# A change to a kernel

A Trainium2 kernel in raw Bass. Each change is traced through the code before it is run; then its result is given, and at the end why.

## The inputs

From the reference program:

~~~python
kernel_name = 'mk_decoder_postln_d1_seqx_r4_bd1d26'
~~~

The reference program's inputs, by name, type and shape:

~~~text
x: float32 [16, 256, 256]
ctx_1024: float32 [16, 256, 256]
L0_attn_wq: float32 [256, 256]
L0_attn_bq: float32 [256]
L0_attn_wk: float32 [256, 256]
L0_attn_bk: float32 [256]
L0_attn_wv: float32 [256, 256]
L0_attn_bv: float32 [256]
L0_attn_wo: float32 [256, 256]
L0_attn_bo: float32 [256]
L0_attn_w1: float32 [16, 256]
L0_attn_b1: float32 [256]
L0_attn_w2: float32 [256, 16]
L0_attn_b2: float32 [16]
L0_attn_hadamard: float32 [8, 8]
L0_attn_rot: float32 [16, 8, 3]
L0_xattn_wq1: float32 [16, 16, 16]
L0_xattn_wk1: float32 [16, 16, 16]
L0_xattn_wq2: float32 [16, 16, 16]
L0_xattn_wk2: float32 [16, 16, 16]
L0_xattn_wv: float32 [16, 16, 16]
L0_xattn_wo: float32 [256, 256]
L0_xattn_gain: float32 []
L0_ffn_router_w: float32 [256, 4]
L0_ffn_router_b: float32 [4]
L0_ffn_load_balancer: float32 [4]
L0_ffn_sw_w1: float32 [256, 1024]
L0_ffn_sw_w3: float32 [256, 1024]
L0_ffn_sw_w2: float32 [1024, 256]
L0_ffn_me_eq_w: float32 [256, 256]
L0_ffn_me_eq_b: float32 [256]
L0_ffn_me_wv: float32 [256, 256]
L0_ffn_me_bv: float32 [256]
L0_ffn_me_wo: float32 [256, 256]
L0_ffn_me_bo: float32 [256]
L0_ffn_me_c1w: float32 [256, 512]
L0_ffn_me_c1b: float32 [512]
L0_ffn_me_c2w: float32 [512, 256]
L0_ffn_me_c2b: float32 [256]
L0_ffn_ce_syn_w: float32 [256, 256]
L0_ffn_ce_syn_b: float32 [256]
L0_ffn_ce_wv: float32 [256, 256]
L0_ffn_ce_bv: float32 [256]
L0_ffn_ce_wo: float32 [256, 256]
L0_ffn_ce_bo: float32 [256]
L0_ffn_ce_n1g: float32 [256]
L0_ffn_ce_n1b: float32 [256]
L0_ffn_ce_f1w: float32 [256, 512]
L0_ffn_ce_f1b: float32 [512]
L0_ffn_ce_f2w: float32 [512, 256]
L0_ffn_ce_f2b: float32 [256]
L0_ffn_ce_n2g: float32 [256]
L0_ffn_ce_n2b: float32 [256]
L0_ffn_ce_gen_w: float32 [256, 256]
L0_ffn_ce_gen_b: float32 [256]
L0_ffn_ml_w1: float32 [256, 1024]
L0_ffn_ml_b1: float32 [1024]
L0_ffn_ml_w2: float32 [1024, 256]
L0_ffn_ml_b2: float32 [256]
~~~

## The kernel

This version passes the check below. Parts that the changes do not touch are left out, as marked.

~~~python
from contextlib import ExitStack
from concourse import mybir
F32 = mybir.dt.float32
F32R = mybir.dt.float32r
ALU = mybir.AluOpType
ACT = mybir.ActivationFunctionType
AX = mybir.AxisListType
NP = 8
TOK = 512
EPS = 1e-5
SPARE = 163840
TWO_PI = 6.283185307179586
CONST = {}
def const_columns():
    at = 0
# ... lines 16 to 24 left out
        self.at = {}
    def wait_ge(self, sem, count):
        if count > self.at.get(sem.name, 0):
            self.e.wait_ge(sem, count)
            self.at[sem.name] = count
# ... lines 30 to 50 left out
class Place:
    def __init__(self, M, at):
        self.M, self.at = M, at
    def __call__(self, name, shape, dt=F32):
        size = 4
        for n in shape[1:]:
            size *= n
        with ExitStack() as here:
            if self.at:
                self.M.sbt(here, f"below_{name}", [128, self.at // 4])
            t = self.M.sbt(here, name, shape, dt)
        self.at += (size + 31) // 32 * 32
        return t
def due(step, first, every, count):
    k, r = divmod(step - first, every)
    return k if r == 0 and 0 <= k < count else None
def f32(ap):
    return ap.bitcast(F32)
def mm(e, o, l, r, start, stop):
    return e.matmul(o, l, r, start=start, stop=stop, skip_group_check=True)
def mm3(e, o, lh, ll, rh, rl, first, last):
    mm(e, o, lh, rh, first, False)
    mm(e, o, lh, rl, False, False)
    return mm(e, o, ll, rh, False, last)
def dma(e, o, i, sem):
    e.dma_start(o, i).then_inc(sem, 16)
class Mem:
    def __init__(self, nc, ctx, a, out):
        self.nc, self.ctx, self.a, self.out = nc, ctx, a, out
        self.PP = [ctx.enter_context(nc.psum_tensor(f"ps{i}", [128, 2, 512], F32)) for i in range(4)]
        self.P = [self.PP[i // 2][:, i % 2, :] for i in range(8)]
# ... lines 82 to 86 left out
        self.cols = Place(self, 41472)("cols", [128, 20])
        self.BC = Place(self, 46272)("BC", [128, 3, 256])
        self.Wme = Place(self, 4096)("W_me", [128, 2, 2, 512], F32R)
        self.Wce = Place(self, SPARE)("W_ce", [128, 2, 2, 260], F32R)
# ... lines 91 to 102 left out
        at, n = CONST[name]
# ... lines 104 to 114 left out
def phase_a(M):
    nc, a, P, PP, X1, C, ident, nhalf = M.nc, M.a, M.P, M.PP, M.X1, M.C, M.ident, M.nhalf
    NIT = 2 * NP
    NJ = 4 * NIT
    put = Place(M, 0)
# ... lines 120 to 123 left out
    QS1 = Place(M, SPARE)("QS1", [128, 2, 3, TOK], F32R)
# ... lines 125 to 162 left out
    M.spare = SPARE
# ... lines 164 to 230 left out
    def sync(e, first, step):
# ... lines 232 to 236 left out
        def stack(n, c):
            i = n % 3
            w.wait_ge(dve_qs, 4 * n + 2 * c + 2)
            w.wait_ge(pe_w1, 16 * (n - 2))
            w.wait_ge(pool_hi, 2 * n + c + 1)
            for h in range(8):
                dma(e, f32(ST[i][64 * c:64 * c + 48, h, :]), f32(tile(n)[16 * h:16 * h + 16, c, :, :]), d_st[i][c])
# ... lines 244 to 264 left out
        for c in range(2):
            stack(1, c)
        for J in PERIODS:
# ... lines 268 to 289 left out
            if pr is not None:
                stack(*pr)
# ... lines 292 to 297 left out
    def tensor(e, first, step):
# ... lines 299 to 309 left out
        def means(m, free):
# ... lines 311 to 313 left out
            for c in range(2):
                for k in range(2):
                    t = mm(e, P[6][:, 4 * c:4 * c + 4], wvo[:, 0, k, 128 * c:128 * c + 128], XS[:, k, :], c == 0 and k == 0, k == 1)
            t.then_inc(pe_mv, 1)
            return dve_mm, 2 * m + 1
        def means2(m, free):
            w.wait_ge(dve_mm, 2 * m + 2)
            w.wait_ge(*free)
            for k in range(2):
                for b in range(4):
                    t = mm(e, P[6][32 * b:32 * b + 32, 0:256], MM[:, k, b, :], wvo[:, 1, k, :], k == 0, k == 1)
            t.then_inc(pe_mb, 1)
            return dve_mb, m + 1
        def w1(s):
# ... lines 328 to 336 left out
            for c in range(2):
                t = mm(e, P[2 * b + c][:, :], w1s[64 * c:64 * c + 48, 128 * half:128 * half + 128], ST[n % 3][64 * c:64 * c + 48, q, :], True, True)
            t.then_inc(pe_w1, 1)
        def w2(j, free):
# ... lines 341 to 343 left out
            for half in range(2):
                for k in range(4):
                    t = mm(e, P[6][32 * k:32 * k + 32, :], w2p[:, half, :], H1[(4 * j + 2 * half + k // 2) % 8][:, k % 2, :], half == 0, half == 1)
            t.then_inc(pe_w2, 1)
            return dve_ee, j + 1
        def combine_pairs(n, free):
# ... lines 350 to 355 left out
            for g in range(4):
                o = P[7][32 * g:32 * g + 32, :]
                if p < 4:
                    mm(e, o, cs[:, 0, 4 * g + p, :], EE[:, g, :], True, False)
                else:
                    t = mm(e, o, C[:, at:at + 32], EE[:, g, :], True, True)
            if p < 4:
                for half in range(2):
                    for g in range(4):
                        t = mm(e, P[7][32 * g:32 * g + 32, 256 * half:256 * half + 256], cs[:, 1, 4 * g + p, :],
# ... lines 366 to 368 left out
        def norms(n, free):
            w.wait_ge(act_sq, n + 1)
            w.wait_ge(*free)
            for b in range(2):
                t = mm(e, P[7][32 * b:32 * b + 16, 0:256], M.const("hones"), SQ[:, 256 * b:256 * b + 256], True, True)
            t.then_inc(pe_qq, 1)
            return (dve_sm, n // 2 + 1) if n % 2 else (dve_km, n // 2 + 1)
        def attend(p):
# ... lines 377 to 380 left out
            for v in range(2):
                for u in range(2):
                    r = 64 * (p % 2) + 32 * u
                    t = mm(e, P[6 + u][:, 256 * v:256 * v + 256], TA[r:r + 32, 128 * v:128 * v + 128], MB[r:r + 32, :], v == 0, True)
# ... lines 385 to 392 left out
        for h in range(2):
            mm(e, P[4][:, 32 * h:32 * h + 32], w2T[:, 0, 128 * h:128 * h + 128], hri[:, 0, 0:32], h == 0, False)
            mm(e, P[4][:, 32 * h:32 * h + 32], w2T[:, 1, 128 * h:128 * h + 128], hri[:, 1, 0:32], False, True)
        mm(e, P[5][:, 0:1], hri[:, 0, :], b2c[:, 0:1], True, False)
        mm(e, P[5][:, 0:1], hri[:, 1, :], b2c[:, 1:2], False, True).then_inc(pe_fold, 1)
# ... lines 398 to 469 left out
    def vector(e, first, step):
        w = Passed(e)
        seq = Chain(w, dve_seq)
        def split_x(p, k):
# ... lines 474 to 477 left out
            elif k == 1:
                w.wait_ge(dve_x, 2 * p + 1)
                e.tensor_tensor(XH[p % 2][:, :, 1, :], XT[:, :, :], f32(XH[p % 2][:, :, 0, :]), ALU.subtract).then_inc(dve_x, 1)
            else:
# ... lines 482 to 484 left out
                e.tensor_reduce(XS[:, :, q:q + 2], XT[:, :, :].rearrange("q c (b t) -> q c b t", b=2), AX.X, ALU.add).then_inc(dve_xs, 1)
        def attended(p):
            w.wait_ge(pe_att, p + 1)
            w.wait_ge(d_xm, 16 * (p + 1))
            for u in range(2):
                x1 = X1[:, 4 * p + 2 * u:4 * p + 2 * u + 2, :]
                e.tensor_tensor(x1, P[6 + u][:, :].rearrange("q (v n) -> q v n", v=2), XM[:, 2 * u:2 * u + 2, :], ALU.add).then_inc(dve_x1, 1)
        def project(n, c, b):
# ... lines 493 to 498 left out
            e.tensor_scalar(QS[:, c, 0, :], P[b][:, :], bias, None, ALU.add).then_inc(dve_qs, 1)
            w.wait_ge(dve_qs, 4 * n + 2 * c + 1)
            e.scalar_tensor_tensor(out=QS[:, c, 1, :], in0=P[b][:, :], scalar=bias, in1=f32(QS[:, c, 0, :]),
                                   op0=ALU.add, op1=ALU.subtract).then_inc(dve_qs, 1)
        def angles():
            w.wait_ge(d_rot, 16)
            e.tensor_scalar(ang[:, 0, :], rot[:, :], 0.5, TWO_PI / 4, ALU.mult, ALU.add)
# ... lines 506 to 513 left out
            seq.done(e.scalar_tensor_tensor(out=ang[:, :, :], in0=angf[:, :, :], scalar=-TWO_PI, in1=ang[:, :, :], op0=ALU.mult, op1=ALU.add))
            for sign, op in ((-1.0, ALU.is_gt), (1.0, ALU.is_lt)):
# ... lines 516 to 518 left out
                seq.done(e.tensor_tensor(ang[:, :, :], ang[:, :, :], neg[:, :, :], ALU.add))
# ... lines 520 to 538 left out
        e.scalar_tensor_tensor(out=w1s[:, :], in0=f32(w1h[:, :]), scalar=lom[:, 0:1], in1=w1r[:, :], op0=ALU.mult, op1=ALU.add).then_inc(dve_w1s, 1)
# ... lines 540 to 554 left out
        for J in PERIODS:
            for j in ((J - 2,) if J < NJ else (J - 2, J - 1) if J == NJ else ()):
# ... lines 557 to 560 left out
                e.tensor_scalar(EE[:, j % 4, :], P[6][:, :], b2p[:, 0:1], None, ALU.add).then_inc(dve_ee, 1)
# ... lines 562 to 565 left out
            if m is not None:
                w.wait_ge(pe_mv, m + 1)
                e.tensor_scalar(MV[:, 0, :], P[6][:, 0:4], 1.0 / 256, bqk[:, 2, 0:1], ALU.mult, ALU.add)
                e.tensor_scalar(MV[:, 1, :], P[6][:, 4:8], 1.0 / 256, bqk[:, 2, 1:2], ALU.mult, ALU.add).then_inc(dve_mm, 1)
# ... lines 570 to 589 left out
            if m is not None:
# ... lines 591 to 593 left out
                e.tensor_tensor(MB[:, :], P[6][:, 0:256], BO[:, :], ALU.add).then_inc(dve_mb, 1)
# ... lines 595 to 636 left out
    def gpsimd(e, first, step):
# ... lines 638 to 649 left out
        for J in PERIODS:
# ... lines 651 to 654 left out
            if p is not None:
# ... lines 656 to 658 left out
                one.done(e.tensor_scalar(RS[:, :], AG[:, :, 1], EPS, None, ALU.add), pool_seq)
# ... lines 660 to 665 left out
    ends = {"xs": (dve_xs, NP), "stack": [(d_st[0][c], 128 * 5) for c in range(2)], "nrm": dve_nrm, "w1": pe_w1, "w2": (pe_w2, NJ),
# ... lines 667 to 669 left out
NU = 4 * NP
NB = 2 * NP
NS = 8 * NU
LAST_STEP = NS + 51
def phase_b(M, a_end):
    nc, a, P, PP, X1, ident, nhalf = M.nc, M.a, M.P, M.PP, M.X1, M.ident, M.nhalf
    put = Place(M, 0)
# ... lines 677 to 690 left out
    PR = put("PR", [128, 2, 16, 16])
    OC = put("OC", [128, 2, 8, 16])
    OQ = put("OQ", [128, 16, 16])
    VT = [VT0, put("VT1", [128, 4, 16, 32])]
    ones = put("ones_b", [4, 2, TOK], F32R)
    NR0 = put("NR0", [32, 256], F32R)
    OH = put("OH", [128, 2, 2, 2, 2, 128], F32R)
    ON = Place(M, 156928)("ON", [128, 2, 128])
    put = Place(M, M.spare)
    CR = put("CR", [128, 2, TOK])
    put.at = M.spare + 4160
    bd = put("bd", [128, 5, 2, 128])
    wor = put("wor", [128, 2, 256])
    put.at = M.spare + 4160
    QT = [put("QT0", [128, 4, 2, 256], F32R), QT1]
    NM = [put(f"NM{i}", [128, 2, 2, 2, 4]) for i in range(2)]
    NS2 = [put(f"NS2_{i}", [128, 8, 2, 4], F32R) for i in range(2)]
    NR = [NR0, put("NR1", [32, 256], F32R)]
    ngain = put("ngain", [128, 1])
    gains = put("gains", [128, 1])
    kones = put("kones_b", [4, 2])
    ZR = put("ZR", [128, 2, 4, 2])
    VM = put("VM", [128, 16])
    VR = put("VR", [128, 16])
# ... lines 715 to 721 stand in the diff
    T = {}
    n = 0
    for name, wd in (("me_c1w", 512), ("me_woT", 256), ("ce_wvT", 256), ("ce_wo", 256), ("me_wvT", 256),
                     ("me_eqT", 256), ("ce_synT", 256), ("router_w", 4), ("ce_gen_w", 256), ("ce_f1w", 512)):
        T[name] = FB[:, n:n + 2 * wd].rearrange("p (k n) -> p k n", k=2)
        n += 2 * wd
    R1, R2 = [FB[:, n + 1024 * i:n + 1024 * i + 1024].rearrange("p (k n) -> p k n", k=2) for i in range(2)]
# ... lines 729 to 736 stand in the diff
    d_ones = M.sem("b_ones")
    d_cr = M.sem("b_cr")
    d_ld = [[M.sem(f"b_ld{i}_{h}") for h in range(4)] for i in range(2)]
    d_mr = [M.sem(f"b_mr{i}") for i in range(2)]
    d_T = M.sem("b_T")
    d_V = M.sem("b_V")
    pe_g = M.sem("b_pe_g")
    pe_k = M.sem("b_pe_k")
    pe_x = M.sem("b_pe_x")
    pe_v = M.sem("b_pe_v")
    pe_max = M.sem("b_pe_max")
    pe_rows = M.sem("b_pe_rows")
    pe_st = M.sem("b_pe_st")
    pe_pv = M.sem("b_pe_pv")
    pe_o = M.sem("b_pe_o")
    pe_n = M.sem("b_pe_n")
    pe_out = M.sem("b_pe_out")
    pe_fold = M.sem("b_pe_fold")
    act_g = M.sem("b_act_g")
    act_k = M.sem("b_act_k")
    act_x = M.sem("b_act_x")
    act_vt = M.sem("b_act_vt")
    act_nr = M.sem("b_act_nr")
    act_ex = M.sem("b_act_ex")
# ... lines 761 to 774 left out
    dve_fold = M.sem("b_dve_fold")
# ... lines 776 to 784 left out
    def after(w, *names):
        for name in names:
            if name == "stack":
                for end in a_end[name]:
                    w.wait_ge(*end)
            else:
                w.wait_ge(*a_end[name])
    def after_stack(w, n):
        w.wait_ge(a_end["w1"], 16 * (n + 1))
    def k_due(s):
        for m in range(2):
            B = due(s, 8 * m - 37, 16, NB)
            if B is not None:
                return B, m
        return None
    def x_due(s):
        return due(s, -41, 16, NB)
    def v_due(s):
        for i, at in enumerate((-17, -7, -3, -1)):
            p = due(s, at, 32, NP)
            if p is not None and (p > 1 or i):
                return p, i
        for p, at in enumerate((-11, 23)):
            if s == at:
                return p, 0
        return None
# ... lines 811 to 819 stand in the diff
            u = due(s, 5 + 4 * f, 8, NU)
            if u is not None:
                return u, f
        return None
    def values_due(s):
        return due(s, 2, 2, 4 * NU)
    def rows_due(s):
        return due(s, -5, 8, NU)
# ... lines 828 to 834 stand in the diff
            w.wait_ge(pool_c, 4 * p)
            dma(e, CR[:, :, :], ctxT[:, :, p * TOK:(p + 1) * TOK], d_cr)
        def ones_rows(i):
            w.wait_ge(dve_w, 5)
            if i:
                after(w, "w2")
            else:
                after_stack(w, 14)
            for g in range(2):
                dma(e, f32(KT[i][64 * g + 48:64 * g + 52, :, :, :]).rearrange("r i m t -> r i (m t)"),
                    f32(ones[:, :, :]).rearrange("r m t -> r (m t)").unsqueeze(1).to_broadcast([4, 4, 1024]), d_ones)
        def load(B, i):
            p, c = B // 2, B % 2
            if B == 0:
                after_stack(w, 14)
                w.wait_ge(dve_w, 4)
                w.wait_ge(pe_g, 1)
            if B == 1:
                after(w, "w2")
            w.wait_ge(pool_ks, 2 * B + 2)
            w.wait_ge(dve_ks, 2 * B + 2)
            w.wait_ge(pe_st, 16 * (B - 2) + 8 + 2 * i + 2)
            k, q = KT[B % 2], QT[B % 2]
            for g in range(2):
# ... lines 859 to 870 left out
        def load_fold():
# ... lines 872 to 875 left out
            for name in T:
                dma(e, T[name], a[name].rearrange("(c p) n -> p c n", c=2), d_T)
            w.wait_ge(d_ones, 80)
            for o, name in ((vb, "vb"), (vc, "vc"), (v2, "v2"), (br[:, :, :], "br"), (cols[:, :], "cols")):
                dma(e, o, a[name], d_V)
            dma(e, BC[:, 0, :], a["BC"][:, 0, :], d_V)
        def first(i):
            if i == 0:
                load_ctx(0)
            elif i == 1:
# ... lines 886 to 889 left out
        def step(s):
# ... lines 891 to 900 left out
            for i, at in enumerate((-16, -6)):
                if s == at:
                    ones_rows(i)
            if s == NS - 28:
                load_fold()
        return first, step
    def tensor(e):
# ... lines 908 to 935 left out
        def maxima(s):
            u, i, qc = s // 8, s % 8 // 2, s % 2
# ... lines 938 to 942 left out
            for g in range(2):
                t = mm(e, PP[qc][:, g, :].rearrange("p (m n) -> p m n", m=2), q[64 * g:64 * g + 48, i, b, 128 * qc:128 * qc + 128],
                       k[64 * g:64 * g + 48, i, :, 256 * b:256 * b + 256], True, True)
            t.then_inc(pe_max, 1)
        def rows(u):
            w.wait_ge(dve_ns, 2 * u + 2)
            w.wait_ge(*free[6])
            for qc in range(2):
                t = e.transpose(low[0:32, 128 * qc:128 * qc + 128], f32(NS2[u % 2][:, 4 * qc:4 * qc + 4, :, :]).rearrange("p g l n -> p (g l n)"), ident)
            t.then_inc(pe_rows, 1)
            free[6] = (act_nr, u + 1)
        def scores(s):
# ... lines 955 to 960 left out
            for kc in range(2):
                for g in range(2):
                    t = mm(e, P[4 + g][:, 256 * kc:256 * kc + 256], k[64 * g:64 * g + 52, i, m, 256 * b + 128 * kc:256 * b + 128 * kc + 128],
                           q[64 * g:64 * g + 52, i, b, :], kc == 0, True)
            t.then_inc(pe_st, 1)
        def values(v):
# ... lines 967 to 972 left out
            for kc in range(2):
                for g in range(2):
                    for m in range(2):
                        j = 2 * g + m
                        t = mm(e, P[6][32 * j:32 * j + 32, 0:256], VT[p % 2][:, 2 * b + kc, 8 * c + 2 * i + g, :],
                               PX[(2 * v + m) % 3][:, g, kc, :], kc == 0, kc == 1)
            t.then_inc(pe_pv, 1)
            free[6] = (act_ot, v + 1)
        def turn_o(u, f):
            w.wait_ge(act_ot, 4 * u + 2 * f + 2)
            w.wait_ge(*free[7])
            for qc in range(2):
                for i in range(2):
                    t = e.transpose(P[7][:, 256 * qc + 128 * i:256 * qc + 128 * i + 128], OT[f][:, i, 128 * qc:128 * qc + 128], ident)
            t.then_inc(pe_o, 1)
            free[7] = (dve_pr, 2 * u + f + 1)
        def turn_n(u):
            w.wait_ge(pool_on, u + 1)
            w.wait_ge(*free[7])
            for qc in range(2):
                t = e.transpose(P[7][:, 128 * qc:128 * qc + 128], ON[:, qc, :], ident)
            t.then_inc(pe_n, 1)
            free[7] = (dve_oh, u + 1)
        def output(p, b, qc):
            w.wait_ge(dve_oh, 4 * p + 3 + b)
            w.wait_ge(dve_w, 4)
            w.wait_ge(*free[6])
            for c in range(2):
                t = mm3(e, low, OH[:, b, c, 0, qc, :], OH[:, b, c, 1, qc, :], wo[:, c, 0, :], wo[:, c, 1, :], c == 0, c == 1)
# ... lines 1002 to 1009 stand in the diff
            w.wait_ge(dve_red, NS)
            w.wait_ge(dve_fold, f - 1)
            if f < 12 and PRODUCTS[f // 2]:
                dst, left, right, n, there = PRODUCTS[f // 2]
                c = f % 2
                w.wait_ge(dve_fold, there)
                for k in range(2):
                    t = mm(e, P[b][:, 0:n], left[:, k, 128 * c:128 * c + 128], right[:, k, :], k == 0, k == 1)
            elif f == 8:
                for v, m in ((0, RI), (1, T["ce_wo"])):
                    for k in range(2):
                        t = mm(e, P[b][:, 0:256], vc[:, v, k, :], m[:, k, :], v == 0 and k == 0, v == 1 and k == 1)
# ... lines 1022 to 1033 stand in the diff
            w.wait_ge(*free[6])
            for m in range(2):
                for c in range(2):
                    t = mm(e, P[6][:, 128 * (2 * m + c):128 * (2 * m + c) + 128], bd[:, 2 * m + 1, c, :], bd[:, 2 * m, c, :], m == 0 and c == 0, True)
            t.then_inc(pe_g, 1)
            free[6] = (dve_g, 1)
        def step(s):
            if 0 <= s + LEAD < NS:
                maxima(s + LEAD)
            if 0 <= s < NS:
                scores(s)
            v = values_due(s)
            if v is not None:
                values(v)
            u = rows_due(s)
            if u is not None:
                rows(u)
            o = turn_o_due(s)
            if o is not None:
                turn_o(*o)
            u = turn_n_due(s)
            if u is not None:
                turn_n(u)
            k = k_due(s)
# ... lines 1058 to 1072 left out
    def scalar(e):
# ... lines 1074 to 1076 left out
        def first():
            after(w, "xs", "stack")
# ... lines 1079 to 1090 left out
        def step(s):
# ... lines 1092 to 1137 left out
            if 0 <= s < NS:
# ... lines 1139 to 1143 left out
    def vector(e):
# ... lines 1145 to 1149 left out
        def first():
            after(w, "stack")
# ... lines 1152 to 1158 left out
            e.scalar_tensor_tensor(out=gains[:, :], in0=M.const("second"), scalar=ngain[:, 0:1], in1=M.const("others"),
                                   op0=ALU.mult, op1=ALU.add).then_inc(dve_gain, 1)
            w.wait_ge(d_w, 32)
            w4 = bd[:, 4, :, :].rearrange("p c (h e) -> p (c h) e", e=16)
            seq.done(e.tensor_reduce(VM[:, :], w4, AX.X, ALU.add))
# ... lines 1164 to 1171 left out
        def step(s):
            o = out_due(s - 1)
            if o is not None:
                p, b, qc = o
                tile = 4 * p + 2 * b + qc
                w.wait_ge(pe_out, tile + 1)
                e.tensor_tensor(X1[:, tile, :], X1[:, tile, :], low, ALU.add).then_inc(dve_x2, 1)
# ... lines 1179 to 1189 left out
            if 0 <= t < NS:
                u, i, qc = t // 8, t % 8 // 2, t % 2
                w.wait_ge(pe_max, t + 1)
                e.tensor_reduce(NM[u % 2][:, qc, :, :, i], PP[qc][:, :, :].rearrange("p g (m k) -> p g m k", m=2),
# ... lines 1194 to 1202 left out
            if u is not None:
                w.wait_ge(act_oq, u + 1)
                w.wait_ge(pool_on, u)
                e.tensor_reduce(VR[:, :], OQ[:, :, :], AX.X, ALU.add).then_inc(dve_vr, 1)
# ... lines 1207 to 1211 left out
            if s == -45:
                after_stack(w, 13)
                e.tensor_copy(wo[:, :, 0, :], wor[:, :, :]).then_inc(dve_w, 1)
                w.wait_ge(dve_w, 3)
                e.tensor_tensor(wo[:, :, 1, :], wor[:, :, :], f32(wo[:, :, 0, :]), ALU.subtract).then_inc(dve_w, 1)
            if s == -26:
                w.wait_ge(d_ones, 16)
                e.tensor_copy(ones[:, :, :], kones[:, :].unsqueeze(2).to_broadcast([4, 2, TOK])).then_inc(dve_w, 1)
            u = turn_n_due(s - 1)
            if u is not None:
                c, b = u // 2 % 2, u % 2
                w.wait_ge(act_oh, u + 1)
                e.tensor_tensor(OH[:, b, c, 1, :, :], low7.rearrange("p (q t) -> p q t", q=2), f32(OH[:, b, c, 0, :, :]), ALU.subtract).then_inc(dve_oh, 1)
            for v in range(4):
                p = due(s, 57 + 2 * v, 32, NP)
                if p is not None:
                    w.wait_ge(dve_x2, 4 * p + 4)
                    seq.done(e.bn_stats(BN[:, v, :], X1[:, 4 * p + v, :]))
            p = due(s, 65, 32, NP)
            if p is not None:
                seq.wait()
                w.wait_ge(pool_nrm, p)
                for v in range(4):
                    t = e.bn_aggr(AG[:, v, :], BN[:, v, :])
# ... lines 1236 to 1242 stand in the diff
                    router = T["router_w"][:, c, :]
                    w.wait_ge(pool_c, 4 * NP)
                    e.tensor_copy(Wce[:, 0, c, 256:260], router)
                    seq.done(e.tensor_copy(Wce[:, 0, c, 0:256], o[:, 0:256]))
                    seq.wait()
                    e.tensor_tensor(Wce[:, 1, c, 256:260], router, f32(Wce[:, 0, c, 256:260]), ALU.subtract)
                    t = e.tensor_tensor(Wce[:, 1, c, 0:256], o[:, 0:256], f32(Wce[:, 0, c, 0:256]), ALU.subtract)
                elif 10 <= f < 12:
                    c = f % 2
                    seq.done(e.tensor_copy(Wme[:, 0, c, :], o))
                    seq.wait()
                    t = e.tensor_tensor(Wme[:, 1, c, :], o, f32(Wme[:, 0, c, :]), ALU.subtract)
                elif f < 12 and PRODUCTS[f // 2]:
                    dst, left, right, n, there = PRODUCTS[f // 2]
                    c = f % 2
                    t = e.tensor_copy(dst[:, c, 0:n], o[:, 0:n])
                    if f < 2:
                        seq.done(t)
                        seq.wait()
                        t = e.tensor_tensor(RI[:, c, 128 * c:128 * c + 128], RI[:, c, 128 * c:128 * c + 128], ident, ALU.add)
                elif f == 8:
# ... lines 1264 to 1271 stand in the diff
        w = Passed(e)
        one = Serial(w)
        def split_ctx(p, k):
            c = k // 2
            hi = CH[p % 2][:, c, 0, :]
            one.wait()
            if k % 2 == 0:
                w.wait_ge(d_cr, 16 * (p + 1))
                w.wait_ge(pe_v, 4 * (p - 1))
                if p == 1:
                    after(w, "combine")
                one.done(e.tensor_copy(hi, CR[:, c, :]), pool_c)
            else:
                one.done(e.tensor_tensor(CH[p % 2][:, c, 1, :], CR[:, c, :], f32(hi), ALU.subtract), pool_c)
        def clear_vt(i):
            one.wait()
            one.done(e.memset(VT[i][:, :, :, :], 0.0), pool_vt)
            one.wait()
            one.done(e.memset(VT[i][:, :, :, 16:17], 1.0), pool_vt)
        def first():
            after(w, "xs", "stack")
            for k in range(4):
                split_ctx(0, k)
        def step(s):
# ... lines 1296 to 1325 left out
            if u is not None:
                w.wait_ge(dve_pr, 2 * u + 2)
                one.wait()
                one.done(e.tensor_tensor(OC[:, :, :, :].rearrange("p q h e -> p (q h) e"), PR[:, :, 0::2, :].rearrange("p q h e -> p (q h) e"),
                                         PR[:, :, 1::2, :].rearrange("p q h e -> p (q h) e"), ALU.add), pool_oc)
            u = due(s, 15, 8, NU)
            if u is not None:
                w.wait_ge(dve_vr, u + 1)
                one.wait()
                one.done(e.tensor_scalar(VR[:, :], VR[:, :], EPS, None, ALU.add), pool_seq)
# ... lines 1336 to 1342 left out
            if p is not None:
                w.wait_ge(dve_ag, p + 1)
                one.wait()
                one.done(e.tensor_scalar(RS[:, :], AG[:, :, 1], EPS, None, ALU.add), pool_seq)
# ... lines 1347 to 1355 left out
    M.br = br
    ends = {"gathered": [(d_ld[i % 2][i // 2], 64 * NP) for i in range(8)], "values": pe_pv, "scores": pe_st, "projected": (pe_v, 4 * NP),
            "turned": (pe_o, 2 * NU), "small": (d_V, 96), "folds": dve_fold, "normalised": pool_nrm, "output": (pe_out, 4 * NP)}
    return sync, tensor, scalar, vector, gpsimd, ends
TILES = (("ce_f1w", 0, 12288, 2, 512), ("ce_f2w", 0, 20480, 4, 256), ("me_c2w", 0, 28672, 4, 256), ("ce_gen_w", 0, 53248, 2, 256),
# ... lines 1361 to 1363 left out
LOADS = {238: (("sw_w1", 0), ("sw_w3", 0)), 243: (("sw_w2", 0), ("sw_w1", 1)), 258: (("sw_w3", 1), ("sw_w2", 1)),
         259: (("ce_f1w", 0), ("ce_f2w", 0), ("me_c2w", 0)), 278: (("ml_w1", 0), ("ce_gen_w", 0)), 279: (("ml_w1", 1), ("ml_w2", 0), ("ml_w2", 1))}
POOL_TAKES = {243: ("sw_w1", 0), 245: ("sw_w3", 0)}
DVE_TAKES = {250: ("sw_w2", 0), 255: ("sw_w1", 1)}
CHUNK_TAKES = {1: ("sw_w3", 1), 3: ("sw_w2", 1), 5: ("ce_f1w", 0), 6: ("ce_f2w", 0), 8: ("me_c2w", 0), 9: ("ml_w1", 0), 11: ("ml_w1", 1),
# ... lines 1369 to 1386 left out
def phase_c(M, b_end):
    nc, a, P, X1, ident, nhalf = M.nc, M.a, M.P, M.X1, M.ident, M.nhalf
    W = {}
    RAW = {}
    for name, q, at, k, n in TILES:
        W[name, q] = Place(M, at)(f"W_{name}{q}", [128, 2, k, n], F32R)
        RAW[name, q] = Place(M, at + 4 * k * n)(f"R_{name}{q}", [128, k, n])
    W["ce", 0] = M.Wce
    W["me", 0] = M.Wme
    cols, BC, br = M.cols, M.BC, M.br
    NTh = Place(M, 0)("NTh", [128, 2, TOK], F32R)
    put = Place(M, 36864)
    NTl = put("NTl", [128, 2, TOK], F32R)
    put = Place(M, 41568)
# ... lines 1401 to 1404 left out
    put = Place(M, 42176)
    GF = [put(f"GF{i}", [128, TOK]) for i in range(2)]
    put = Place(M, 49344)
# ... lines 1408 to 1416 left out
    XH = Place(M, 65536)("XC", [128, 2, 2, TOK], F32R)
    NN = Place(M, 81920)("NN", [128, 4, 256])
    RR = Place(M, 86016)("RR", [128, 4, 256])
    put = Place(M, 90112)
    GH = [put(f"GH{i}", [128, 2, TOK], F32R) for i in range(4)]
    bf = GF[0][:, 0:256]
    gathered = b_end["gathered"]
# ... lines 1424 to 1466 left out
    def split(w, name, q):
        if (name, q) in ORDER:
            w.wait_ge(dve_w, ORDER.index((name, q)) + 1)
        elif name in ("ce", "me"):
            w.wait_ge(b_end["folds"], 12)
# ... lines 1472 to 1476 left out
        return 3 * j + 1
    def out_stats(j):
        return 3 * j + 3
    def sync(e):
        w = Passed(e)
        def ask(name, q, sem):
            if name in ("sw_w1", "sw_w3", "ml_w1"):
                i = a[name].rearrange("(k p) n -> p k n", k=2)[:, :, 512 * q:512 * q + 512]
            elif name in ("ce_f1w", "ce_gen_w"):
                i = a[name].rearrange("(k p) n -> p k n", k=2)
            else:
                i = a[name].rearrange("(k p) n -> p k n", p=128)[:, 4 * q:4 * q + 4, :]
            dma(e, RAW[name, q][:, :, :], i, sem)
        def early(s):
            if s == 238:
                for end in gathered:
                    w.wait_ge(*end)
                for o, i in ((BC[:, 1:3, :], a["BC"][:, 1:3, :]), (bf, a["BC"][:, 3, :]), (RB[:, :, :], a["RB"]), (gc[:, :, :], a["gc"])):
                    dma(e, o, i, d_tc)
                w.wait_ge(b_end["values"], 112)
                w.wait_ge(*b_end["projected"])
            if s == 243:
                w.wait_ge(b_end["scores"], 240)
            if s == 258:
# ... lines 1501 to 1507 stand in the diff
            for way in LOADS.get(s, ()):
                ask(*way, d_g[s])
        def rest():
            for j in range(NP - 1):
                w.wait_ge(dve_ctr, out_stats(j) + 1)
                dma(e, out_tm[:, 4 * j:4 * j + 4, :], X1[:, 4 * j:4 * j + 4, :], d_out)
            for u in range(2):
                t = 4 * NP - 4 + 2 * u
                w.wait_ge(dve_ctr, 3 * NP + u)
                dma(e, out_tm[:, t:t + 2, :], X1[:, t:t + 2, :], d_out)
            w.wait_ge(d_out, 16 * (NP + 1))
        return early, rest
    def tensor(e):
        w = Passed(e)
        free = M.free
        free[0] = free[1] = (b_end["folds"], 12)
        def load_x(j):
            w.wait_ge(b_end["normalised"], j + 1)
            for c, b in enumerate(in_bank(j)):
                if j:
                    w.wait_ge(*free[b])
                for i in range(4):
                    t = e.transpose(P[b][:, 128 * i:128 * i + 128], X1[:, 4 * j + i, 128 * c:128 * c + 128], ident)
                t.then_inc(pe_x, 1)
                free[b] = (dve_x, 2 * j + c + 1)
        def synergy(j):
# ... lines 1534 to 1536 left out
            for i, b in enumerate(SYN_BANKS):
# ... lines 1538 to 1562 left out
        def generate(j):
# ... lines 1564 to 1566 left out
            for i, b in enumerate(GEN_BANKS):
# ... lines 1568 to 1577 left out
        def layer(name, hc, hi, lo, b):
            q = 0 if name in ("ce_f1w", "me") else hc // 4
# ... lines 1580 to 1584 left out
        def first(j, i):
# ... lines 1586 to 1594 left out
                if hc > 1:
                    w.wait_ge(dve_b, 8 * j + hc - 1)
                else:
                    w.wait_ge(*free[b + 1])
                layer("sw_w3", hc, hi, lo, b + 1).then_inc(pe_b, 1)
                return
            if x == "ce":
                w.wait_ge(dve_nt, 2 * j + 2)
                if hc % 2:
                    w.wait_ge(dve_b, 8 * j + 7 + hc // 2)
                else:
                    w.wait_ge(act_g, 24 * j + 7 + hc // 2)
            else:
                w.wait_ge(act_g, 24 * j + i - 3)
            if x == "ce":
                t = layer("ce_f1w", hc, NTh, NTl, b)
            else:
                t = layer("me" if x == "me" else "ml_w1", hc, hi, lo, b)
            t.then_inc(pe_a, 1)
        def second(n, tiles=range(4), done=pe_second):
            j, i = n // 24, n % 24
            x, hc = chunk(i)
            name, last = {"sw": ("sw_w2", 7), "ce": ("ce_f2w", 3), "me": ("me_c2w", 3), "ml": ("ml_w2", 7)}[x]
            g = GH[n % 4]
# ... lines 1619 to 1625 stand in the diff
                if hc == 0 and v % 2 == 0:
                    if x == "me":
                        w.wait_ge(dve_ff, 2 * j + u + 1)
                    else:
                        w.wait_ge(dve_add, ADDS * j + 2 * u + {"sw": -2, "ce": 2, "ml": second_added(j) + 2}[x])
                t = mm3(e, o, g[:, 0, 128 * v:128 * v + 128], g[:, 1, 128 * v:128 * v + 128], wt[:, 0, hc % 4, :], wt[:, 1, hc % 4, :],
                        hc == 0 and v % 2 == 0, hc == last)
            if done is pe_second or hc == last:
                t.then_inc(done, 1)
        def work(j, i):
            first(j, i)
            if i == 5:
                turn_n(j)
            if i == 20:
                gen_turn(j)
            if i == 22:
                generate(j)
            if i >= LAG:
                if i < 23 or j + 1 < NP:
                    second(24 * j + i - LAG)
            elif i and j:
                second(24 * j + i - LAG)
            if i == 23 and j + 1 < NP:
                load_x(j + 1)
# ... lines 1650 to 1667 left out
    def scalar(e):
        w = Passed(e)
        def load_x(j):
            w.wait_ge(b_end["scores"], 240)
            w.wait_ge(pe_a, 24 * j)
            for c, b in enumerate(in_bank(j)):
                w.wait_ge(pe_x, 2 * j + c + 1)
                e.activation(XH[:, c, 0, :], P[b], ACT.Copy).then_inc(act_x, 1)
        def take(name, q):
            hi, raw = W[name, q][:, 0, :, :], RAW[name, q][:, :, :]
            landed(w, name, q)
            if name in ("ce_f1w", "ce_gen_w"):
                w.wait_ge(d_tc, 64)
                v = 0 if name == "ce_f1w" else 1
                for k in range(2):
                    t = e.activation(hi[:, k, :], raw[:, k, :], ACT.Copy, bias=0.0, scale=gc[:, v, k:k + 1])
            else:
                t = e.activation(hi, raw, ACT.Copy)
            t.then_inc(act_w, 1)
        def work(j, i):
            n = 24 * j + i
            x, hc = chunk(i)
            g, o = GF[n % 2], P[first_bank(i)]
            w.wait_ge(pe_a, n + 1)
            w.wait_ge(dve_h, 2 * n - 2)
            w.wait_ge(dve_rb, 1)
# ... lines 1694 to 1700 stand in the diff
            if i == 3:
# ... lines 1702 to 1708 stand in the diff
                    e.activation(NTh[:, c, :], P[7 - c], ACT.Copy).then_inc(act_nt, 1)
            if i == 20:
                w.wait_ge(pe_a, 24 * j + 12)
                for c in range(2):
                    w.wait_ge(pe_gt, 2 * j + c + 1)
                    e.activation(NTh[:, c, :], P[7 - c], ACT.Copy).then_inc(act_gt, 1)
            if i == 23 and j + 1 < NP:
                load_x(j + 1)
            if j == 0 and i in CHUNK_TAKES:
                take(*CHUNK_TAKES[i])
        def early(s):
            if s == INPUT + 1:
                load_x(0)
            if s in EARLY:
                work(0, EARLY[s])
        def rest():
            for j in range(NP):
                for i in range(0 if j else len(EARLY), 24):
                    work(j, i)
        return early, rest
    def vector(e):
        w = Passed(e)
        seq = Chain(w, dve_seq)
        def load_x(j):
            for c, b in enumerate(in_bank(j)):
                w.wait_ge(act_x, 2 * j + c + 1)
                e.tensor_tensor(XH[:, c, 1, :], P[b], f32(XH[:, c, 0, :]), ALU.subtract).then_inc(dve_x, 1)
        def take(name, q):
# ... lines 1737 to 1743 left out
            if name in ("ce_f1w", "ce_gen_w"):
                v = 0 if name == "ce_f1w" else 1
# ... lines 1746 to 1751 left out
        def rows():
            w.wait_ge(d_tc, 64)
            e.tensor_tensor(RB[:, 0, :], RB[:, 0, :], RB[:, 1, :], ALU.add)
            e.tensor_tensor(BC[:, 2, :], BC[:, 2, :], bf, ALU.add).then_inc(dve_rb, 1)
            w.wait_ge(b_end["folds"], 10)
# ... lines 1757 to 1759 left out
        def synergy(j):
            w.wait_ge(dve_rb, 1)
            w.wait_ge(b_end["folds"], 9)
            w.wait_ge(b_end["values"], 128)
            w.wait_ge(pe_nt, 2 * j)
            for i, b in enumerate(SYN_BANKS):
                w.wait_ge(pe_syn, 4 * j + i + 1)
                e.tensor_tensor(NN[:, i, :], P[b][:, 0:256], BC[:, 0, :], ALU.add)
                e.tensor_tensor(LG[:, i, :], P[b][:, 256:260], RB[:, 0, :], ALU.add).then_inc(dve_syn, 1)
# ... lines 1769 to 1783 left out
        def route(j):
# ... lines 1785 to 1798 left out
            seq.done(e.tensor_tensor(ge, ge, gt, ALU.add))
            seq.wait()
            seq.done(e.tensor_reduce(SL[:, :, :].rearrange("p t i -> p (t i)"), GE[:, :, :, :].rearrange("p t i j -> p (t i) j"), AX.X, ALU.add))
            seq.wait()
            seq.done(e.tensor_scalar(SL[:, :, :], SL[:, :, :], 1.5, None, ALU.is_ge))
        def route2(j):
# ... lines 1805 to 1807 left out
            seq.done(e.tensor_reduce(SS[:, :], LS[:, :, :], AX.X, ALU.add))
# ... lines 1809 to 1812 left out
        def route3(j):
            w.wait_ge(act_ls, j + 1)
            seq.done(e.tensor_scalar(LS[:, :, :], LS[:, :, :], 0.5, 0.5, ALU.mult, ALU.add))
# ... lines 1816 to 1822 left out
        def add_expert(j, k, n, count):
# ... lines 1824 to 1826 left out
            for v in range(4):
                o = P[4 + v // 2][:, 256 * (v % 2):256 * (v % 2) + 256]
                e.scalar_tensor_tensor(out=X1[:, 4 * j + v, :], in0=o, scalar=PB[:, v, k:k + 1], in1=X1[:, 4 * j + v, :],
                                       op0=ALU.mult, op1=ALU.add).then_inc(dve_add, 1)
        def add_bias(j, k):
            w.wait_ge(dve_br, 1)
            w.wait_ge(dve_add, ADDS * j + 4 * k + (0 if j else 4))
            for v in range(4):
                e.scalar_tensor_tensor(out=X1[:, 4 * j + v, :], in0=BR[:, k - 1, :], scalar=PB[:, v, k:k + 1], in1=X1[:, 4 * j + v, :],
                                       op0=ALU.mult, op1=ALU.add).then_inc(dve_add, 1)
        def generate(j):
            w.wait_ge(dve_add, ADDS * j + 20)
            for v, b in enumerate(GEN_BANKS):
                w.wait_ge(pe_gen, 4 * j + v + 1)
                e.scalar_tensor_tensor(out=X1[:, 4 * j + v, :], in0=P[b][:, 0:256], scalar=PB[:, v, 2:3], in1=X1[:, 4 * j + v, :],
                                       op0=ALU.mult, op1=ALU.add).then_inc(dve_add, 1)
        def scaled(j):
            w.wait_ge(dve_ctr, syn_stats(j) + 1)
            w.wait_ge(pe_gt, 2 * j)
            w.wait_ge(*b_end["turned"])
            seq.done(e.tensor_tensor(RR[:, :, :], NN[:, :, :], BC[:, 1, :].unsqueeze(1).to_broadcast([128, 4, 256]), ALU.mult))
        def shifted(j):
            seq.wait()
            e.tensor_tensor(RR[:, :, :], RR[:, :, :], BC[:, 2, :].unsqueeze(1).to_broadcast([128, 4, 256]), ALU.add).then_inc(dve_rr, 1)
        def ff_add(j):
            w.wait_ge(pe_second, 24 * j + 12)
            w.wait_ge(dve_rr, j + 1)
            for u in range(2):
                e.tensor_tensor(RR[:, 2 * u:2 * u + 2, :], P[4 + u].rearrange("p (v n) -> p v n", v=2), RR[:, 2 * u:2 * u + 2, :],
                                ALU.add).then_inc(dve_ff, 1)
        def work(j, i):
# ... lines 1858 to 1865 left out
            w.wait_ge(b_end["scores"], 256)
# ... lines 1867 to 1926 left out
        def rest():
# ... lines 1928 to 1933 left out
            for u in range(2):
                w.wait_ge(pe_last, u + 1)
                w.wait_ge(dve_add, ADDS * NP - 4)
                for v in (2 * u, 2 * u + 1):
                    o = P[4 + u][:, 256 * (v % 2):256 * (v % 2) + 256]
                    e.scalar_tensor_tensor(out=x1[:, v, :], in0=o, scalar=PB[:, v, 3:4], in1=x1[:, v, :],
                                           op0=ALU.mult, op1=ALU.add).then_inc(dve_add, 1)
# ... lines 1941 to 1955 left out
    def gpsimd(e):
# ... lines 1957 to 1965 left out
        def root(q):
# ... lines 1967 to 1969 left out
            one.done(e.tensor_scalar(RS[:, :], AG[:, :, 1], EPS, None, ALU.add), pool_seq)
# ... lines 1971 to 1984 left out
        def rest():
# ... lines 1986 to 1988 left out
            for u in range(2):
# ... lines 1990 to 1993 left out
                one.done(e.tensor_scalar(rs, ag, EPS, None, ALU.add), pool_seq)
# ... lines 1995 to 2000 left out
        M = Mem(nc, ctx, a, out)
# ... lines 2002 to 2051 left out
def layout(inputs):
    import numpy as np
    g = {k: np.asarray(v) for k, v in inputs.items()}
# ... lines 2055 to 2057 left out
    f = np.float32
    x = g["x"].reshape(4096, 256)
    ctxv = g["ctx_1024"].reshape(4096, 256)
    c = np.zeros((128, NCONST), f)
    def put(name, v):
        at, n = CONST[name]
        c[:, at:at + n] = v
    p = np.arange(128)
    put("ident", np.eye(128, dtype=f))
    k32 = np.arange(32)
    put("sre", ((p[:, None] // 32 == k32[None] // 8) & (p[:, None] % 32 == k32[None] % 8)).astype(f))
    put("sim", ((p[:, None] // 32 == k32[None] // 8) & (p[:, None] % 32 == 8 + k32[None] % 8)).astype(f))
    put("hones", (p[:, None] // 8 == np.arange(16)[None]).astype(f))
    hm = np.zeros((128, 2, 16), f)
    slot = np.arange(16)
# ... lines 2073 to 2075 left out
    i4 = np.arange(4)
    put("upper", (i4[:, None] < i4[None]).astype(f).reshape(1, 16))
    put("lower", (i4[:, None] > i4[None]).astype(f).reshape(1, 16))
    put("hmask", hm.reshape(128, 32))
    lo = np.zeros((128, 1), f)
# ... lines 2081 to 2084 left out
    put("second", second.astype(f))
    put("others", (~second).astype(f))
    r = {"consts": c, "x": x, "xT": x.T, "gain": np.broadcast_to(X["gain"].reshape(1, 1), (128, 1))}
    for k in ("wq", "wk", "wv", "wo"):
        r[k] = A[k]
    w1 = np.zeros((128, 256), f)
    for k in range(2):
        w1[64 * k:64 * k + 48] = np.repeat(A["w1"], 3, 0)
    r["w1s"] = w1
    ones = np.zeros((4, 2), f)
# ... lines 2095 to 2097 left out
    r["b1c"] = A["b1"].reshape(2, 128).T
    r["bqkv"] = np.stack([A[k].reshape(2, 128).T for k in ("bq", "bk", "bv")], 1)
    r["w2T"] = A["w2"].T.reshape(2, 8, 256).transpose(1, 0, 2)
    hri = np.zeros((8, 2, 128), f)
    for j in range(4):
        for k in range(2):
            hri[:, k, 32 * j + 8 * k:32 * j + 8 * k + 8] = A["hadamard"]
    r["hri"] = hri
    r["b2c"] = A["b2"].reshape(2, 8).T
    rot = np.zeros((128, 4, 4), f)
    for k in range(4):
        rot[:, k, :] = A["rot"][head[4 * k + p // 32], 0:4, 0]
    r["rotP"] = rot.reshape(128, 16)
    r["bo"] = A["bo"].reshape(1, 256)
    bd = np.zeros((128, 5, 2, 128), f)
    for k, name in enumerate(("wq1", "wk1", "wq2", "wk2", "wv")):
        for c in range(2):
            for h in range(8):
                w = X[name][8 * c + h]
                bd[16 * h:16 * h + 16, k, c, 16 * h:16 * h + 16] = w.T if name == "wv" else w
    r["bdw"] = bd
    r["xwoT"] = X["wo"].T
    r["ctxT"] = ctxv.T
    for k in ("sw_w1", "sw_w3", "sw_w2", "ml_w1", "ml_w2", "me_c1w", "me_c2w", "ce_wo", "router_w", "ce_gen_w", "ce_f1w", "ce_f2w"):
        r[k] = Fn[k]
    for k, w in (("me_eqT", "me_eq_w"), ("me_wvT", "me_wv"), ("me_woT", "me_wo"), ("ce_synT", "ce_syn_w"), ("ce_wvT", "ce_wv")):
# ... lines 2124 to 2130 stand in the diff
    r["br"] = np.repeat(np.stack([Fn[k] for k in ("me_c2b", "ce_gen_b", "ml_b2")])[None], 128, 0)
    r["cols"] = np.concatenate([col("me_c1b"), col("ce_f1b"), col("ml_b1"), np.zeros((128, 4), f)], 1)
    r["BC"] = np.repeat(np.stack([Fn[k] for k in ("ce_bo", "ce_n1g", "ce_n1b", "ce_f2b")])[None], 128, 0)
    r["RB"] = np.repeat(np.stack([Fn["router_b"], Fn["load_balancer"]])[None], 128, 0)
    return {k: np.ascontiguousarray(v) for k, v in r.items()}
_OUT = "out_0_dram"
def kernel(**inputs):
    import numpy as np
    import concourse.bacc as bacc
    from concourse.bass_utils import run_bass_kernel_spmd
    nc = bacc.Bacc("TRN2", target_bir_lowering=False, num_devices=1)
    laid = layout(inputs)
    aps = {k: nc.dram_tensor(f"in_{k}_dram", v.shape, mybir.dt.from_np(v.dtype), kind="ExternalInput").ap()
           for k, v in laid.items()}
    out = nc.dram_tensor(_OUT, (4096, 256), F32, kind="ExternalOutput").ap()
    build_program(nc, aps, out)
    r = run_bass_kernel_spmd(nc, [{f"in_{k}_dram": v for k, v in laid.items()}], core_ids=[0])
    return r.results[0][_OUT].reshape(16, 256, 256)
~~~

## The check

Each version is built for the chip and then run in the instruction-level simulator with its race detector on. The run must end, and the outputs must be finite and agree with the reference within bounds. A version can fail by a data race, a semaphore race, a deadlock, NaN or inf, wrong values, a read of memory that it has not written, or a refusal by the build. The simulator fills memory that was never written with NaN and refuses most reads of bytes that still belong to an earlier tile. The race detector takes semaphore waits and drains, with what follows from them, as order. Queue order serves between TensorE's matmuls and transposes, except in the row-tile case below; on another engine it does not order a compute instruction's write after an earlier compute instruction's read, whatever the distance. It also counts as data races, when nothing orders them, two engines on one PSUM bank and 32-partition quadrant, reads included; two matmuls from different row tiles of one tiling mode into one bank and quadrant; and two Pool instructions in which different Q7 cores both read or both write the same 16 partitions, the cores being counted from each operand's start partition. A wait on an engine's compute instruction covers its earlier compute instructions. Most reads of SBUF or PSUM bytes last written under another tensor's name are refused, padding included.

## Change 1, to the kernel above

~~~diff
--- before.py
+++ after.py
@@ -715,7 +715,7 @@
     BN = put("BNb", [128, 4, 6])
     AG = put("AGb", [128, 4, 2])
     RS = put("RSb", [128, 4])
-    FB = Place(M, 0)("FB", [128, 8976])
+    FB = Place(M, 0)("FB", [128, 9228])
     br = Place(M, 143360)("br", [128, 3, 256])
     cols, BC, Wce, Wme = M.cols, M.BC, M.Wce, M.Wme
     ctxT = a["ctxT"].rearrange("(c p) t -> p c t", c=2)
@@ -729,8 +729,10 @@
     n += 2048
     RI = FB[:, n:n + 512].rearrange("p (k n) -> p k n", k=2)
     vc = FB[:, n + 512:n + 1024].rearrange("p (v k n) -> p v k n", v=2, k=2)
-    vb = FB[:, n + 1024:n + 1032].rearrange("p (v k) -> p v k", v=4)
-    v2 = FB[:, n + 1032:n + 1288].rearrange("p (k n) -> p k n", k=2)
+    v2 = FB[:, n + 1024:n + 1280].rearrange("p (k n) -> p k n", k=2)
+    vb = FB[:, n + 1280:n + 1538]
+    rows4 = vb[:, 0:256].rearrange("p (v k m) -> p v k m", v=4, k=2)
+    sums, BS = vb[:, 256:258], T["me_woT"].rearrange("p k n -> p (k n)")
     PRODUCTS = ((RI, T["ce_wvT"], T["ce_wo"], 256, 0), (R1, T["me_woT"], T["me_c1w"], 512, 0), (Wce, T["ce_synT"], RI, 256, 2),
                 (R2, T["me_wvT"], R1, 512, 4), None, (Wme, T["me_eqT"], R2, 512, 8))
     d_w = M.sem("b_w")
@@ -811,9 +813,11 @@
     def out_due(s):
         for b in range(2):
             for qc in range(2):
-                p = due(s, 41 + 8 * b + 4 * qc, 32, NP)
+                p = due(s, 41 + 8 * b + 4 * qc, 32, NP - 1)
                 if p is not None:
                     return p, b, qc
+                if s == (NS + 11, NS + 13, NS + 19, NS + 21)[2 * b + qc]:
+                    return NP - 1, b, qc
         return None
     def turn_o_due(s):
         for f in range(2):
@@ -828,7 +832,7 @@
     def turn_n_due(s):
         return due(s, 23, 8, NU)
     def fold_due(s):
-        return due(s, NS - 12, 1, 13)
+        return 13 if s == NS + 2 else due(s, NS - 12, 1, 13)
     def sync(e):
         w = Passed(e)
         def load_ctx(p):
@@ -1002,8 +1006,8 @@
             t.then_inc(pe_out, 1)
             free[6] = (dve_x2, 4 * p + 2 * b + qc + 1)
         def fold(f):
-            b = f % 2 if f < 12 else 4
-            if f == 12:
+            b = f % 2 if f < 12 else f - 8
+            if f >= 12:
                 w.wait_ge(act_ex, NS)
             w.wait_ge(d_T, 160)
             w.wait_ge(d_V, 96)
@@ -1022,12 +1026,14 @@
             elif f == 9:
                 for k in range(2):
                     t = mm(e, P[b][:, 0:256], v2[:, k, :], T["ce_gen_w"][:, k, :], k == 0, k == 1)
+            elif f == 12:
+                for k in range(2):
+                    for v, m in enumerate((R2, R1, T["me_c1w"], T["ce_f1w"])):
+                        t = mm(e, P[b][32 * v:32 * v + 32, :], rows4[:, v, k, :], m[:, k, :], k == 0, k == 1)
             else:
-                for col in range(8):
-                    at = 128 * (col % 4)
-                    for v, m in ((0, R2), (1, R1), (2, T["me_c1w"])) if col < 4 else ((3, T["ce_f1w"]),):
-                        for k in range(2):
-                            t = mm(e, P[b][:, col:col + 1], m[:, k, at:at + 128], vb[:, v, k:k + 1], col == 0 and v == 0 and k == 0, True)
+                w.wait_ge(dve_fold, 13)
+                for c in range(4):
+                    t = mm(e, P[b][:, 2 * c:2 * c + 2], BS[:, 128 * c:128 * c + 128], sums, c == 0, True)
             t.then_inc(pe_fold, 1)
         def first():
             w.wait_ge(d_w, 32)
@@ -1236,7 +1242,7 @@
                 t.then_inc(dve_ag, 1)
             f = fold_due(s - 1)
             if f is not None:
-                o = P[f % 2 if f < 12 else 4]
+                o = P[f % 2 if f < 12 else f - 8]
                 w.wait_ge(pe_fold, f + 1)
                 if 4 <= f < 6:
                     c = f % 2
@@ -1264,8 +1270,11 @@
                     t = e.tensor_tensor(BC[:, 0, :], BC[:, 0, :], o[:, 0:256], ALU.add)
                 elif f == 9:
                     t = e.tensor_tensor(br[:, 1, :], br[:, 1, :], o[:, 0:256], ALU.add)
+                elif f == 12:
+                    t = e.tensor_copy(BS, o)
                 else:
-                    t = e.tensor_tensor(cols[:, 0:8], cols[:, 0:8], o[:, 0:8], ALU.add)
+                    c8 = cols[:, 0:8].rearrange("p (x c) -> p c x", x=2)
+                    t = e.tensor_tensor(c8, c8, o[:, 0:8].rearrange("p (c x) -> p c x", x=2), ALU.add)
                 t.then_inc(dve_fold, 1)
         return first, step
     def gpsimd(e):
@@ -1501,7 +1510,7 @@
                 w.wait_ge(b_end["scores"], 256)
                 w.wait_ge(b_end["values"], 128)
             if s == 259:
-                w.wait_ge(b_end["folds"], 13)
+                w.wait_ge(b_end["folds"], 14)
             if s == 278:
                 w.wait_ge(*b_end["output"])
                 w.wait_ge(dve_br, 1)
@@ -1619,7 +1628,7 @@
             w.wait_ge(dve_h, 2 * n + 2)
             split(w, name, hc // 4)
             wt = W[name, hc // 4]
-            w.wait_ge(b_end["folds"], 13)
+            w.wait_ge(b_end["folds"], 14)
             for v in tiles:
                 u = v // 2
                 o = P[4 + u][:, 256 * (v % 2):256 * (v % 2) + 256]
@@ -1694,7 +1703,7 @@
             if x == "sw":
                 e.activation(g[:, :], o, ACT.Silu, bias=0.0, scale=1.0).then_inc(act_g, 1)
             else:
-                w.wait_ge(b_end["folds"], 13)
+                w.wait_ge(b_end["folds"], 14)
                 col = {"ce": 4, "me": 0, "ml": 8}[x] + hc
                 f = ACT.Relu if x == "ce" else ACT.Gelu
                 e.activation(g[:, :], o, f, bias=cols[:, col:col + 1], scale=1.0).then_inc(act_g, 1)
@@ -1702,7 +1711,7 @@
                 w.wait_ge(dve_ls, j + 1)
                 e.activation(LS[:, :, :], LS[:, :, :], ACT.Tanh, bias=0.0, scale=0.5).then_inc(act_ls, 1)
             if i == 5:
-                w.wait_ge(b_end["folds"], 13)
+                w.wait_ge(b_end["folds"], 14)
                 w.wait_ge(pe_gen, 4 * j)
                 for c in range(2):
                     w.wait_ge(pe_nt, 2 * j + c + 1)
@@ -2124,7 +2133,9 @@
         r[k] = Fn[w].T
     def col(name):
         return Fn[name].reshape(-1, 128).T
-    r["vb"] = np.stack([col(k) for k in ("me_eq_b", "me_bv", "me_bo", "ce_n1b")], 1)
+    vb = np.stack([col(k) for k in ("me_eq_b", "me_bv", "me_bo", "ce_n1b")], 1)
+    sums = np.stack([(p % 32 == 0) & (p < 96), p == 96], 1).astype(f)
+    r["vb"] = np.concatenate([np.repeat(vb.reshape(128, 8), 32, 1), sums], 1)
     r["vc"] = np.stack([np.repeat(col(k)[:, :, None], 128, 2) for k in ("ce_syn_b", "ce_bv")], 1)
     r["v2"] = np.repeat(col("ce_n2b")[:, :, None], 128, 2)
     r["gc"] = np.stack([col("ce_n1g"), col("ce_n2g")], 1)
~~~

### Trace

1. The diff, hunk by hunk:
 - `FB` grows from 8976 to 9228 floats.
 - `v2` moves to n+1024. `vb` becomes 258 floats, split into `rows4` and `sums`. `BS` is a flat alias of `T["me_woT"]`.
 - `out_due` moves the last pass (p=7) to NS+11, 13, 19, 21.
 - `fold_due` adds fold 13 at NS+2.
 - The bank is f-8, so fold 12 uses P[4] and fold 13 uses P[5].
 - Fold 12 on PE becomes four column tiles of row products. Fold 13 sums them through `BS` and `sums`.
 - On DVE, fold 12 copies P[4] to `BS` and fold 13 adds into `cols[:, 0:8]`.
 - Waits on `folds` rise from 13 to 14 in sync (s=259), `second` and two places in scalar.
 - `layout` builds `vb` as [128, 258].

2. Offsets inside `FB`. The widths sum to 512+256·6+4+256+512 = 2820, doubled to 5640. R1 and R2 bring n to 7688. RI is 7688..8200, vc 8200..8712, v2 8712..8968, vb 8968..9226. The tensor's 9228 floats hold that. Does the DMA shape match? `np.repeat(vb.reshape(128, 8), 32, 1)` is 256 wide, plus two columns gives 258, equal to `vb`.

3. Do the new tail bytes collide? `vb` ends at byte 36904. Phase C's `NTl` starts at 36864, so 40 bytes are shared, `sums` (36896..36904) among them. The last reader is fold 13. `NTh` is written by ACT after `w.wait_ge(b_end["folds"], 14)` at i == 5, but the line that writes `NTl` is left out. Which phase B buffers lie at 35904..36904 depends on lines 677-690, also left out, so no finding rests on that.

4. Fold 12 on PE. The stationary operand is `rows4[:, v, k, :]`, 128 by 32, and the moving operand `m[:, k, :]`, 128 by 512, so the output is 512 fp32, one bank. The outputs start at partitions 0, 32, 64, 96. With k outermost, does a later start clear a sibling's bits? The Trainium skill's PSUM page says a start clears the bank only in the quadrants written. Each v has its own quadrant and all its starts fall at k == 0, so the k == 1 products add correctly. All matmuls use the full 128 rows, so no two row tiles meet.

5. Fold 13 on PE. `w.wait_ge(dve_fold, 13)` needs folds 0..12 finished on DVE. The stationary operand is 128 columns of `BS`, the moving one `sums` [128, 2]. Column 0 selects rows 0, 32, 64 (R2, R1, me_c1w), column 1 row 96 (ce_f1w). Output columns 2c and 2c+1 are seen as (c x), and `c8` views cols as x*4+c, so me chunks land in 0..3 and ce chunks in 4..7, as before. Only c == 0 starts and the columns are disjoint, so the arithmetic matches the old sum.

6. Banks P[4] and P[5]. Both folds wait `act_ex, NS`, so every score read by ACT is over. DVE reads P[4] after pe_fold 13 and P[5] after pe_fold 14. `second` in phase C, which writes P[4 + u], now waits for 14. That gap is closed.

7. Can fold 13 hang? Tensor at 256 issues fold 12. Vector at 257 (`fold_due(s - 1)`) copies. Tensor at 258 waits dve_fold 13 and vector at 259 adds. Sync waits for 14 at 259 and feeds nothing either fold needs, since its DMAs for them went out at 228. No cycle shows in the printed lines.

8. The shifted outputs. Tensor and vector both call `out_due`, one step apart. b=0 needs dve_oh 31, from u=30, turned at 23+240=263 and stored at 264. Output is at 267. b=1 needs u=31, turned at 271, with output at 275 and 277. The statistics of p=7 start at 57+224=281, and sync waits for `output` at 278. `free[6]` follows the same emission order. The schedule is consistent.

9. Who else owns the bytes of `BS`? `me_c1w` takes FB floats 0..1024, so `me_woT` is floats 1024..1536, bytes 4096..6144. Its product readers are folds 2 and 3, long finished. But `self.Wme = Place(self, 4096)("W_me", [128, 2, 2, 512], F32R)` occupies bytes 4096..12288. `Wme[:, 0, 0, :]` is 512 floats from 4096, exactly `BS`.

10. Order of the two writers. Fold 10 (c=0) runs `seq.done(e.tensor_copy(Wme[:, 0, c, :], o))` and then the low part. Fold 11 does c=1. Fold 12 then runs `t = e.tensor_copy(BS, o)`. Is this a race first? DVE reads `Wme[:, 0, 0, :]` in fold 10's subtraction. PE fold 12 waits `dve_fold, f - 1` = 11, which counts fold 10, and DVE fold 12 waits pe_fold 13. The overwrite is therefore ordered after fold 10, with no race, and it certainly lands after `Wme` is final.

11. Is `Wme` filled again before use? Its writers in print are folds 10 and 11. Phase C sets `W["me", 0] = M.Wme`, and `split` for "me" waits only for folds 12, which promises completion of the copy from fold 11. No printed load restores it: the printed `LOADS`, `POOL_TAKES` and `DVE_TAKES` name no "me". `layer("me" ...)` is reached at chunks 12 to 15 of j=0. Its act_g wait covers ce activations that waited for folds 14, so the matmul reads after fold 12's copy. The bytes of hi plane k=0 were last written as `FB`, not `W_me`.

12. Other aliases: `BS` does not touch `me_c1w` (0..4096) or `ce_f1w` (18464..22560), so fold 12's operands survive. The printed lines put `NTh` (0..4096) after folds 14.

13. Weighing. The arithmetic, bank use and schedule of the new folds hold. The copy into `BS` replaces the high half of the fused weight, on every schedule and in order. The first `me` matmul of phase C reads bytes that belong to another tensor's name, which the simulator refuses. Without that refusal the values would be wrong. A race in the unseen layout around byte 36000 remains only possible. The forecast is a refused read of overwritten `W_me` bytes.

Verdict before the run: it reads memory that it has not written, or goes out of bounds (chance of passing: 4 in 100).

### Result

The version read memory that it had not written, or went out of bounds.

~~~text
RuntimeError: Attempt to read data for sbuf tensor W_me (id: 15) accessed memory that's potentially conflicting with
  - FB (line 101, 
~~~

## Trying a fix

Steps 9, 10, 11 and 13 found this: `W_me` is the refused read's tensor, and `FB`, line 101, the conflicting name; the message is cut after it. `BS` needs 512 floats outside `Wme`; `T["me_eqT"]`, bytes 12288 to 14336, is last read by fold 11.

~~~diff
--- before.py
+++ after.py
@@ -733,5 +733,5 @@
     vb = FB[:, n + 1280:n + 1538]
     rows4 = vb[:, 0:256].rearrange("p (v k m) -> p v k m", v=4, k=2)
-    sums, BS = vb[:, 256:258], T["me_woT"].rearrange("p k n -> p (k n)")
+    sums, BS = vb[:, 256:258], T["me_eqT"].rearrange("p k n -> p (k n)")
     PRODUCTS = ((RI, T["ce_wvT"], T["ce_wo"], 256, 0), (R1, T["me_woT"], T["me_c1w"], 512, 0), (Wce, T["ce_synT"], RI, 256, 2),
                 (R2, T["me_wvT"], R1, 512, 4), None, (Wme, T["me_eqT"], R2, 512, 8))
~~~

`BS` now starts where `Wme` ends. The copy of fold 12 waits for `pe_fold` 13, so it follows both readers of `me_eqT`, folds 10 and 11. The tile `ce_f1w` at 12288 is loaded only after `folds` 14, so its later writes follow fold 13. The remaining risk is a left-out tile or buffer: one over the new place, or one near byte 36000 that meets the longer `vb`. Both look unlikely. Chance of passing: 88 in 100.

The patched version passed the check.

The pass confirms that the new place for `BS` cures the fault, and that the vector sums with the longer `vb`, the two row folds and the shifted outputs hold under this check; the patched version was not run on a chip. It adds no wait and gives up no part of the change. That the tile `ce_f1w` loads only after `folds` 14 is in print: `LOADS` names it at 259 alone.

## Why change 1 failed

The deciding rule is the check's: most reads of bytes last written under another tensor's name are refused, this one among them. Order does not help, since the copy of fold 12 comes after the writes of folds 10 and 11 on the same engine. The reading instruction is likely the `me` call of `layer` on TensorE.

In the passing kernel fold 12 wrote only `cols[:, 0:8]`, so nothing printed landed on `W_me` after fold 11.

On a chip, the old placement would leave bias products in one quarter of `W_me` and give wrong results; this follows from the code and was not run.

The trace in hindsight. The forecast was right. Steps 9 to 11 decided it: the byte ranges, the order of folds 10 to 12, and the lack of any printed refill. Step 13 is false in "replaces the high half of the fused weight": `BS` is 512 of the 1024 high floats per partition, only k = 0, as step 9 had it. Step 11's "chunks 12 to 15" rests on the left-out chunk table. Step 3's doubt about the tail near byte 36000 is settled for the check: the patched version keeps the same `FB` size and the same `vb`. Its pass likewise supports steps 4 to 8 on fold 12's quadrants, fold 13's sums and the shifted outputs.

To carry over. When a change reuses a spent region of a hand-placed buffer as scratch, compute its bytes and compare them with every separately placed tensor that at that time holds data still to be read, not only with the region's own former readers.
